# A change to a kernel

A Trainium2 kernel in raw Bass. Each change is traced through the code before it is run; then its result is given, and at the end why.

## The inputs

From the reference program:

~~~python
kernel_name = 'mk_decoder_preln_d1_seqx_r8_6ef2df'
~~~

The reference program's inputs, by name, type and shape:

~~~text
x: float32 [8, 256, 128]
ctx_1024: float32 [8, 1601, 128]
mask_Bx1x1xS2_ff0: float32 [8, 1, 1, 1601]
L0_attn_Wq: float32 [128, 128]
L0_attn_Wk: float32 [128, 128]
L0_attn_Wv: float32 [128, 128]
L0_attn_Wo: float32 [128, 128]
L0_attn_rel_emb: float32 [32, 16]
L0_xattn_cq_w: float32 [128, 128]
L0_xattn_cq_b: float32 [128]
L0_xattn_ck_w: float32 [128, 128]
L0_xattn_ck_b: float32 [128]
L0_xattn_cv_w: float32 [128, 128]
L0_xattn_cv_b: float32 [128]
L0_xattn_co_w: float32 [128, 128]
L0_xattn_co_b: float32 [128]
L0_xattn_co_g: float32 [128]
L0_xattn_co_be: float32 [128]
L0_xattn_sq_w: float32 [128, 128]
L0_xattn_sq_b: float32 [128]
L0_xattn_sk_w: float32 [128, 128]
L0_xattn_sk_b: float32 [128]
L0_xattn_sv_w: float32 [128, 128]
L0_xattn_sv_b: float32 [128]
L0_xattn_so_w: float32 [128, 128]
L0_xattn_so_b: float32 [128]
L0_xattn_so_g: float32 [128]
L0_xattn_so_be: float32 [128]
L0_xattn_fi_w: float32 [128, 512]
L0_xattn_fi_b: float32 [512]
L0_xattn_fo_w: float32 [512, 128]
L0_xattn_fo_b: float32 [128]
L0_xattn_fo_g: float32 [128]
L0_xattn_fo_be: float32 [128]
L0_ffn_w_gate: float32 [128, 8]
L0_ffn_w_gate_up: float32 [8, 128, 1024]
L0_ffn_w_down: float32 [8, 512, 128]
~~~

## The kernel

This version passes the check below. Parts that the changes do not touch are left out, as marked.

~~~python
import numpy as np
import concourse.bass as bass
from concourse import mybir
from contextlib import ExitStack
F32 = mybir.dt.float32
F32R = mybir.dt.float32r
BF16 = mybir.dt.bfloat16
U32 = mybir.dt.uint32
I32 = mybir.dt.int32
ALU = mybir.AluOpType
ACT = mybir.ActivationFunctionType
AX = mybir.AxisListType
B, S, D = 8, 256, 128
H, HD = 16, 8
NCTX = 1601
TOK = B * S
NT = TOK // 128
QT = S // 128
PAIRS = H // 2
HALF, ROW_TERMS, ROW_MASK = 64, 3, 51
SELF_ROWS, CROSS_ROWS = 51, 54
# ... lines 22 to 37 left out
CTX_TILES = (NCTX + 127) // 128
LAST_BATCH = B - 1
MASK_COLS, MASK_REST = divmod(B * NCTX, 128)
# ... lines 41 to 61 left out
class Build:
# ... lines 63 to 67 left out
    def sb(self, name, shape, dt=F32, stack=None):
        self.names += 1
        return (stack or self.stack).enter_context(self.nc.sbuf_tensor(f"{name}_{self.names}", shape, dt))
    def sem(self, name, stack):
# ... lines 72 to 74 left out
        self.sems.append(self.nc.alloc_semaphore(f"{name}_{self.names}"))
        return self.sems[-1]
    def lasting(self, name, stack):
        self.names += 1
        s = self.nc.alloc_semaphore(f"{name}_{self.names}")
# ... lines 80 to 85 left out
def allocate(k):
    nc = k.nc
    k.X = k.sb("X", [128, NT, D])
# ... lines 89 to 107 left out
    k.HALF = k.sb("HALF", [128, NT])
    k.BANK = [k.stack.enter_context(nc.psum_tensor(f"bank{i}", [128, 512], F32)) for i in range(8)]
    k.RING = [bank[:, :] for bank in k.BANK]
    k.PO, k.PX = k.BANK[6], k.BANK[7]
    def dram(name, shape, dt):
        return nc.dram_tensor(name, shape, dt, kind="Internal")
# ... lines 114 to 117 left out
    k.dC = dram("ctx_k_parts", [B, 2, 4 * HD + 3, PAIRS, NCTX], BF16)
# ... lines 119 to 123 left out
    k.dMask = dram("mask_parts", [3, B * NCTX], BF16)
ROW = {n: i for i, n in enumerate(["cv_b", "co_b", "co_g", "co_be", "sv_b", "so_b", "so_g", "so_be",
# ... lines 126 to 130 left out
def zeros(k, shape, ones=False):
    return bass.AP(tensor=k.ins["fills"].tensor, offset=int(ones) * (TOK // 2),
                   ap=[[0, n] for n in shape] + [[1, TOK // 2]])
# ... lines 134 to 143 left out
def load_queries(k, sp, n, c, sem, pairs=slice(0, PAIRS), halves=(0, 1)):
    load_terms(k, sp, k.dQ[n], k.QP, RUNS_Q, c, sem, pairs, halves)
def load_keys(k, sp, n, c, sem, pairs=slice(0, PAIRS), halves=(0, 1)):
    load_terms(k, sp, k.dK[n], k.KP, RUNS_K, c, sem, pairs, halves)
# ... lines 148 to 154 left out
def load_terms(k, sp, dram, rows, runs, c, sem, pairs, halves):
    tokens = slice(512 * c, 512 * (c + 1))
    for s in halves:
        r = HALF * s + ROW_TERMS
# ... lines 159 to 162 left out
def store_terms(sp, dram, parts, c, sem):
    for s in range(2):
        sp.dma_start(dram.ap()[s].rearrange("(a d) p n -> (d p) a n", a=3)[:, :, 512 * c:512 * (c + 1)],
                     parts[HALF * s:HALF * (s + 1), :, 512 * c:512 * (c + 1)]).then_inc(sem, 16)
NTILES = CTX_TILES
def batch_of(g):
    return divmod(g, PAIRS)
def head_sums(k, bank, slot_of, b, kinds=(0, 1)):
# ... lines 171 to 186 left out
def join_and_measure(k, v, g, out, projected, other, sems):
    added, stats, meanvar, eps_added = sems
    nc, four = k.nc, slice(4 * g, 4 * g + 4)
# ... lines 190 to 199 left out
def root(k, pl, g, eps_added, rstd):
    four = slice(4 * g, 4 * g + 4)
    pl.wait_ge(eps_added, g + 1)
    k.nc.gpsimd.tensor_tensor(k.RSTD[:, four], k.RSTD[:, four], k.HALF[:, four], ALU.pow).then_inc(rstd, 1)
class Front:
# ... lines 205 to 208 left out
    def __init__(self, k, st):
# ... lines 210 to 221 left out
        self.REST = k.sb("rest", [H, NREL], stack=st)
# ... lines 223 to 298 left out
    def scalar(self, act):
        k, nc, I = self.k, self.k.nc, self.k.ins
# ... lines 301 to 309 left out
        nc.scalar.copy(self.REST[:, :], k.RING[0][0:H, 0:NREL]).then_inc(self.table_taken, 1)
# ... lines 311 to 345 left out
    def vector(self, v):
        k, nc = self.k, self.k.nc
        nc.vector.memset(self.MASK[:, MASK_COLS:], 0.0).then_inc(self.mask_cleared, 1)
        def measure(g):
            v.wait_ge(self.x_in[g], 16)
            for t in range(4 * g, 4 * g + 4):
                nc.vector.bn_stats(k.STAT[:, t, :], k.X[:, t, :]).then_inc(self.stats, 1)
# ... lines 353 to 358 left out
        def normalise(g):
            v.wait_ge(self.rstd, g + 1)
            for t in range(4 * g, 4 * g + 4):
                nc.vector.tensor_scalar(k.Y[:, t, :], k.X[:, t, :], k.MV[:, t, 0:1], k.RSTD[:, t:t + 1],
# ... lines 363 to 374 left out
        split_parts(v, nc.vector, self.table_split, 0, [self.FPARTS[:, a, 0:NREL] for a in range(3)], self.REST[:, :])
# ... lines 376 to 388 left out
        what, c = self.ITEMS[i]
# ... lines 390 to 393 left out
    def gpsimd(self, pl):
        k, nc = self.k, self.k.nc
        def find_root(g):
            four = slice(4 * g, 4 * g + 4)
            pl.wait_ge(self.eps_added, g + 1)
            nc.gpsimd.tensor_tensor(k.RSTD[:, four], k.RSTD[:, four], k.HALF[:, four], ALU.pow).then_inc(self.rstd, 1)
        nc.gpsimd.memset(self.FPARTS[:, :, NREL:PITCH], 0.0).then_inc(self.pad_set, 1)
        nc.gpsimd.memset(k.HALF[:, :], -0.5).then_inc(self.half_set, 1)
# ... lines 402 to 419 left out
    def wait_for_tables(self, eng, p):
        for n, pairs in enumerate(self.GROUPS):
# ... lines 422 to 428 left out
        what, c = self.ITEMS[i]
# ... lines 430 to 432 left out
    def sync(self, sp, qk_in, sums):
        k, I = self.k, self.k.ins
        x = I["x"].rearrange("b (q p) d -> p (b q) d", p=128)
        for g in range(4):
            sp.dma_start(k.X[:, 4 * g:4 * g + 4, :], x[:, 4 * g:4 * g + 4, :]).then_inc(self.x_in[g], 16)
        sp.dma_start(self.ANTI, I["constants"][:, 128:256]).then_inc(self.anti_in, 16)
        sp.wait_ge(self.mask_cleared, 1)
        rest = 128 * MASK_COLS
        for dst, src in [(self.BROW[0:1, :, :], I["column_b"].unsqueeze(0)), (self.QKW, I["qk_w"].rearrange("w p n -> p w n")),
                         (self.MASK[:, 0:MASK_COLS], bass.AP(tensor=I["mask"].tensor, offset=0,
                                                             ap=[[MASK_COLS, 128], [1, MASK_COLS]])),
                         (self.MASK[0:1, MASK_COLS:], bass.AP(tensor=I["mask"].tensor, offset=rest,
# ... lines 445 to 447 left out
        for s in range(2):
            fill_group(k, sp, k.QP, HALF * s, False, slice(0, 512), self.rows_set)
            fill_group(k, sp, k.KP, HALF * s, True, slice(0, 512), self.rows_set)
        sp.wait_ge(self.table_taken, 1)
        sp.dma_start(k.dF.ap()[:, 0:NREL], self.F).then_inc(self.sums_stored, 16)
        def load_tables(n):
            heads = slice(2 * self.GROUPS[n][0], 2 * self.GROUPS[n][-1] + 2)
# ... lines 455 to 458 left out
        def load_sums(n):
            heads = slice(2 * self.GROUPS[n][0], 2 * self.GROUPS[n][-1] + 2)
# ... lines 461 to 472 left out
        early, late = slice(0, PAIRS // 2), slice(PAIRS // 2, PAIRS)
# ... lines 474 to 487 left out
        for c in range(1, 4):
            for s in range(2):
                tokens = slice(512 * c, 512 * (c + 1))
                fill_group(k, sp, k.QP, HALF * s, False, tokens, self.rows_rest)
                fill_group(k, sp, k.KP, HALF * s, True, tokens, self.rows_rest)
# ... lines 493 to 500 left out
        def place_mask(b):
            for s in range(2):
                src = bass.AP(tensor=flat.tensor, offset=b * NCTX, ap=[[0, PAIRS], [B * NCTX, 3], [1, NCTX]])
# ... lines 504 to 527 left out
class Middle:
# ... lines 529 to 558 left out
            nc.tensor.matmul(k.RING[4 + i % 4], k.WQK[:, WQ["S"] + (what == "k"), :], k.XT[:, 512 * c:512 * (c + 1)],
                             start=True, stop=True).then_inc(self.made, 1)
# ... lines 561 to 633 left out
        what, c = self.ITEMS[i]
# ... lines 635 to 646 left out
    def prepare(self, i):
        k = self.k
        x, row, four = (k.Y, "so_b", slice(4 * i, 4 * i + 4)) if i < 4 else (k.X, "fo_be", slice(4 * i - 16, 4 * i - 12))
# ... lines 650 to 652 left out
        what, c = self.ITEMS[i]
# ... lines 654 to 656 left out
    def sync(self, sp, qk_in, sums):
        k = self.k
        take, spread, give, place = sums
        for s in range(2):
            fill_rows(k, sp, k.QP, HALF * s, False, self.rows_set)
# ... lines 662 to 664 left out
        for pairs, done in ((slice(0, PAIRS // 2), self.first_in), (slice(PAIRS // 2, PAIRS), self.rest_in)):
# ... lines 666 to 685 left out
def phase_self(k, name):
# ... lines 687 to 689 left out
    GRAIN, PM, SCORE = [k.BANK[0], k.BANK[1], k.PX], k.BANK[2], k.BANK[3:6]
# ... lines 691 to 715 left out
    turn = {x: n for n, x in enumerate(turns)}
    def grain_bank(what, n):
        return GRAIN[turn[what, n] % 3]
    with ExitStack() as st:
# ... lines 720 to 730 left out
        MG = k.sb("MG", [128, 3, 2, 2, QT], stack=st)
        MN = k.sb("MN", [128, 3, 2, 2, QT], stack=st)
# ... lines 733 to 775 left out
        def copy_maxima(copy, eng, u, heads, done):
            b, p = batch_of(2 * u)
            eng.wait_ge(m_turned, u + 1)
            for s in heads:
                rows = slice(HALF * s, HALF * s + 3)
                last = copy(k.QP[rows, p:p + 2, b * S:(b + 1) * S],
# ... lines 782 to 784 left out
        def _(pe):
# ... lines 786 to 793 left out
            def half(s):
                return slice(HALF * s, HALF * s + SELF_ROWS)
            def wait_for_grain(u, i):
                b, p = batch_of(2 * u + i // 2)
# ... lines 798 to 807 left out
            def grain_product(u, i, bank, qt):
                b, p = batch_of(2 * u + i // 2)
                a, rows = b * S + 128 * qt, half(1 - i % 2)
                last = nc.tensor.matmul(bank[:, S * qt:S * (qt + 1)], k.QP[rows, p, a:a + 128],
                                        k.KP[rows, p, b * S:(b + 1) * S], start=True, stop=True)
                if qt == QT - 1:
                    last.then_inc(grain_made, 1)
            def grain(u, i):
                if u < 2:
                    bank = wait_for_grain(u, i)
                    for qt in range(QT):
                        grain_product(u, i, bank, qt)
            def scores(u, i):
                n, s = 4 * u + i, i % 2
                b, p = batch_of(2 * u + i // 2)
# ... lines 823 to 827 left out
                for c in range(4 if bias else 0):
                    table = k.U[:, 2 * p + s, 0:S]
                    both = bass.AP(tensor=table.tensor, offset=table.offset + 224 - 32 * c,
                                   ap=[table.ap[0], [-128, QT], [1, S]])
# ... lines 832 to 838 left out
                for t in range(QT):
                    a = b * S + 128 * t
                    last = nc.tensor.matmul(bank[:, S * t:S * (t + 1)], k.KP[half(s), p, a:a + 128],
                                            k.QP[half(s), p, b * S:(b + 1) * S], start=not bias,
                                            stop=(not bias or t == QT - 1), skip_group_check=bias)
                    if t == QT - 1:
                        last.then_inc(s_ready, 1)
                    if u + 2 < UNITS:
                        grain_product(u + 2, i, ahead, t)
            def values(u, i):
# ... lines 849 to 853 left out
                for t in range(QT):
                    for c in range(4):
                        b, p = batch_of(2 * u + c // 2)
                        last = nc.tensor.matmul(k.PO[32 * c:32 * c + HD + 1, 0:S],
                                                k.VPS[:, QT * b + t, 2 * p + c % 2, :],
                                                PT[(4 * u + c) % 8][:, S * t:S * (t + 1)],
                                                start=(t == 0), stop=(t == QT - 1), skip_group_check=True)
                last.then_inc(pv_done, 1)
            def max_rows(u, i):
# ... lines 863 to 870 left out
                for pair in range(2):
                    for s in range(2):
                        for q in range(QT):
                            c = S * pair + 128 * q
                            last = nc.tensor.transpose(out[HALF * s:HALF * s + 3, c:c + 128],
# ... lines 876 to 892 left out
        def _(act):
# ... lines 894 to 912 left out
        def _(v):
            front.vector(v)
            def maxima(u, i):
# ... lines 916 to 931 left out
                if bias:
                    nc.vector.memset(TOUCH[0:1, n % 2:n % 2 + 1], 0.0)
                    for q in range(QT):
                        last = nc.vector.tensor_tensor_reduce(
                            out=JUNK[:, 2 * (n % 2) + q, :], in0=bank[:, S * q:S * (q + 1)],
                            in1=k.UQ[:, 2 * p + s, 128 * q:128 * q + S][:, ::-1], scale=1.0, scalar=-3.0e38,
                            op0=ALU.add, op1=ALU.max, accum_out=MG[:, u % 3, j, s, q:q + 1])
                    last.then_inc(grain_read, 1)
                else:
                    nc.vector.tensor_reduce(MN[:, u % 3, j, s, :], bank[:, :].rearrange("p (q n) -> p q n", q=QT),
                                            AX.X, ALU.max, negate=True).then_inc(grain_read, 1)
            def negate(u, i):
                v.wait_ge(grain_read, 4 * u + 4)
                if u >= 3:
                    v.wait_ge(max_split, 4 * (u - 2))
                nc.vector.tensor_scalar(MN[:, u % 3, :, :, :], MG[:, u % 3, :, :, :], -1.0, None,
                                        ALU.mult).then_inc(neg_ready, 1)
            def reciprocals(b, i):
                v.wait_ge(sums_in, 16 * (b + 1))
                if b > 0:
                    v.wait_ge(rec_out, 16 * b)
                nc.vector.reciprocal(SUMS[:, 1, :], SUMS[:, 0, :]).then_inc(compact_done, 1)
            def scale(b, i):
                v.wait_ge(rec_in, 16 * (b + 1))
                v.wait_ge(sums_turned, b + 1)
                nc.vector.tensor_tensor(k.CAT[:, b * S:(b + 1) * S], grain_bank("c", b)[:, 0:S], REC,
                                        ALU.mult).then_inc(sums_done, 1)
            def divide_last(b, i):
                bank = grain_bank("c", b)
                v.wait_ge(sums_turned, b + 1)
                v.wait_ge(sums_done, b)
                nc.vector.reciprocal(REC, bank[:, S:2 * S]).then_inc(rec_done, 1)
                v.wait_ge(rec_done, 1)
                nc.vector.tensor_tensor(k.CAT[:, b * S:(b + 1) * S], bank[:, 0:S], REC,
                                        ALU.mult).then_inc(sums_done, 1)
            actions = {"g": maxima, "r": reciprocals, "c": scale, "e": divide_last}
            if bias:
                actions["neg"] = negate
            else:
                actions["m"] = lambda u, i: copy_maxima(nc.vector.tensor_copy, v, u, (1,), m_rows_second)
            run(dve_plan, actions)
        @block.gpsimd
        def _(pl):
            front.gpsimd(pl)
            nc.gpsimd.memset(ZERO[:, :], 0.0).then_inc(zero_made, 1)
            pl.wait_ge(zero_made, 1)
            def copy(out, x):
                return nc.gpsimd.tensor_tensor(out, x, ZERO[:, :].broadcast_to(list(x.shape)), ALU.add)
            def split_maxima(u, i):
                if bias:
                    pl.wait_ge(neg_ready, u + 1)
                else:
                    pl.wait_ge(grain_read, 4 * u + 4)
                if u >= 3:
                    pl.wait_ge(m_turned, u - 2)
                x = MN[:, u % 3, :, :, :].rearrange("p j s q -> p (j s q)")
                parts = [MP[:, u % 3, :, a] for a in range(3)]
                copy(parts[0], x).then_inc(max_split, 1)
                pl.wait_ge(max_split, 4 * u + 1)
                nc.gpsimd.tensor_tensor(x, x, parts[0], ALU.subtract).then_inc(max_split, 1)
                pl.wait_ge(max_split, 4 * u + 2)
                copy(parts[1], x).then_inc(max_split, 1)
                pl.wait_ge(max_split, 4 * u + 3)
                nc.gpsimd.tensor_tensor(parts[2], x, parts[1], ALU.subtract).then_inc(max_split, 1)
                if not bias and UNITS // 2 <= u < UNITS // 2 + 8:
                    front.prepare(u - UNITS // 2)
            run(pool_plan, {"split": split_maxima})
# ... lines 999 to 1007 stand in the diff
    plan = []
    for j in range(T):
        t = j + LEAD
        plan.append(("s", t % T, t // T))
        if t % T == T - 2:
            plan.append(("h", T - 1, t // T))
        if j in (5, 10) and rounds:
            plan.append(rounds[j // 10])
        if j == 1 and p < 3:
            plan.append((("e", "r", "c")[p], 0, 0))
        if j in bursts:
            if bursts[j] == 1:
                plan.append(("m", 0, 1))
# ... lines 1021 to 1028 stand in the diff
            half = 1 - i % 2 if i < NTILES - 1 else 0
        if what == "g":
            order.append((rest[half] or rest[1 - half]).pop(0))
            half = 1 - half
    return order
def cross_steps(actions):
    for step in range(-2, B * PAIRS + 1):
        b, p = divmod(step, PAIRS)
        for what, i, ahead in cross_plan(p):
            if what not in actions:
                continue
            if what in ("T", "K", "V"):
                if 0 <= b < LAST_BATCH:
                    actions[what](b + 1, i)
            elif what in "rc":
                if 0 < b < B:
                    actions[what](b - 1, i)
            elif what == "e":
                if b == B:
                    actions[what](b - 1, i)
            elif 0 <= step + ahead < B * PAIRS:
                actions[what](step + ahead, i)
def cross_ring():
    turns = [(what, 0, i) for what in "TKV" for i in range(4)]
    cross_steps({what: lambda unit, i, what=what: turns.append((what, unit, i)) for what in "smceTKV"})
# ... lines 1054 to 1064 stand in the diff
    GRAIN, RING = k.BANK[0:4], [k.BANK[4], k.BANK[5], k.PX]
    NG = len(GRAIN)
    TURNS = cross_ring()
    turn = {x: n for n, x in enumerate(TURNS)}
    def bank_of(what, unit, i):
        return RING[turn[what, unit, i] % 3]
    fours = [list(range(t, min(t + 4, T))) for t in range(0, T, 4)]
    LOADS = 16 * 2 * 3
    Q_LOADS = 16 * 2 * len(RUNS_Q)
    with ExitStack() as st:
        VP = [k.sb(f"VP{i}", [128, T, H, HD + 1], stack=st) for i in range(2)]
        own = k.sb("PT", [128, NP - 2, 2 * S], stack=st)
        xt = k.XT[:, :].rearrange("p (r n) -> p r n", r=4)
        PT = [own[:, i, :] for i in range(NP - 2)] + [xt[:, 2, :], xt[:, 3, :]]
        KF = xt[:, 0:2, :]
        OT = k.sb("OT", [128, NO, S], stack=st)
        MG = k.sb("MG", [128, 4, 4, 4], stack=st)
        MN = k.sb("MN", [128, 4, 4], stack=st)
        MP = k.sb("MP", [128, 4, 4, 3], BF16, stack=st)
        REC = k.sb("REC", [128, S], stack=st)
        SUMS = k.sb("SUMS", [128, 4, SEGMENT], stack=st)
        ZERO = k.sb("ZERO", [128, 1], stack=st)
        CN = k.sb("CN", [128, T, D], stack=st)
        CT = k.sb("CT", [128, T * 128], stack=st)
        KPARTS = k.sb("KPARTS", [128, 3, N], BF16, stack=st)
        KF0 = OT[:, 0:4, :].rearrange("p (c j) n -> p c (j n)", c=2)
        QF = k.CAT[:, :].rearrange("p (c n) -> p c n", c=4)
        QPARTS = own[:, :, :].bitcast(BF16).rearrange("p r n -> p (r n)").rearrange("p (a n) -> p a n", a=3)
        def sem(n):
            return k.sem(n, st)
        m_ready, m_read = sem("m_ready"), sem("m_read")
        neg_ready, max_split, m_turned, m_rows = sem("neg_ready"), sem("max_split"), sem("m_turned"), sem("m_rows")
        s_ready, exp_done, pv_done = sem("s_ready"), sem("exp_done"), sem("pv_done")
        o_read, sums_turned, rec_done, sums_done = sem("o_read"), sem("sums_turned"), sem("rec_done"), sem("sums_done")
        sums_out, sums_in, sums_added = sem("sums_out"), sem("sums_in"), sem("sums_added")
        compact_done, rec_out, rec_in = sem("compact_done"), sem("rec_out"), sem("rec_in")
        qk_in = [sem(f"qk_in{c}") for c in range(4)]
        vp_set, zero_made, psum_cleared = sem("vp_set"), sem("zero_made"), sem("psum_cleared")
        ctx_in, ctx_turned, ctx_t_taken = sem("ctx_in"), sem("ctx_turned"), sem("ctx_t_taken")
        k_made, k_taken, k_split, k_stored = sem("k_made"), sem("k_taken"), sem("k_split"), sem("k_stored")
        v_made, v_taken = sem("v_made"), sem("v_taken")
        k_first, q_made, q_taken, q_stored = sem("k_first"), sem("q_made"), sem("q_taken"), sem("q_stored")
        q_split = [sem("q_split_first"), sem("q_split_rest")]
        rows_set, late_in, first_half = sem("rows_set"), sem("late_in"), sem("first_half")
        k_rest, projected, added, stats, meanvar = (sem(n) for n in ("k_rest", "projected", "added", "stats", "meanvar"))
        eps_added, rstd, normed, y_turned, x_taken = (sem(n) for n in
                                                      ("eps_added", "rstd", "normed", "y_turned", "x_taken"))
        kp_in = [sem(f"kp_in{p}") for p in range(PAIRS)]
        block = st.enter_context(nc.Block())
        @block.tensor
        def _(pe):
            def take_bank(what, unit, i):
                n = turn[what, unit, i]
                if n >= 3:
                    old, a, j = TURNS[n - 3]
                    if old == "s":
                        pe.wait_ge(exp_done, T * a + j + 1)
                    elif old == "m":
                        pe.wait_ge(m_rows, a + 1)
                    elif old in "ce":
                        pe.wait_ge(sums_done, a + 1)
                    elif old == "T":
                        pe.wait_ge(ctx_t_taken, 4 * a + j + 1)
                    elif old == "K":
                        pe.wait_ge(k_taken, 4 * a + j + 1)
                    else:
                        pe.wait_ge(v_taken, 4 * a + j + 1)
                return RING[n % 3]
# ... lines 1133 to 1140 stand in the diff
                    pe.wait_ge(rows_set, 16 * 12)
                    pe.wait_ge(q_taken, 4)
                if p == 0 and u == 0 and b % 2 == 0:
# ... lines 1144 to 1151 stand in the diff
                    pe.wait_ge(m_rows, g + 1)
                if i == T - 1:
                    pe.wait_ge(first_half, g + 1)
                    tile_product(g, i, 1, bank_of("s", g, i), 1).then_inc(s_ready, 1)
                    return
                bank = take_bank("s", g, i)
                tile_product(g, i - i % 2, i % 2, bank, 0)
                tile_product(g, i - i % 2 + 1, i % 2, bank, 1).then_inc(s_ready, 1)
            def tile_product(g, t, s, bank, at):
                b, p = batch_of(g)
                half = slice(HALF * s, HALF * s + CROSS_ROWS)
                return nc.tensor.matmul(bank[0:rows[t], S * at:S * (at + 1)], k.KP[half, p, 128 * t:128 * t + rows[t]],
                                        k.QP[half, p, b * S:(b + 1) * S], start=True, stop=True)
            def last_tile(g, i):
                tile_product(g, i, 0, take_bank("s", g, i), 0).then_inc(first_half, 1)
            def values(g, i):
                b, p = batch_of(g)
                pe.wait_ge(exp_done, T * g + V_BURSTS[i][-1] + 1)
                if i == 0:
                    if g > 0:
                        pe.wait_ge(o_read, g)
                    if p == 0:
                        pe.wait_ge(v_taken, 4 * (b + 1))
                for t in V_BURSTS[i]:
                    for s in range(2):
                        n, at = (t - t % 2 + s, t % 2) if t < T - 1 else (t, s)
                        spans = [(t % 2, 0, S)] if t < T - 1 else [(0, 0, S // 2), (1, S // 2, S // 2)]
                        for half, q, w in spans:
                            c = 2 * half + s
                            last = nc.tensor.matmul(k.PO[32 * c:32 * c + HD + 1, q:q + w],
                                                    VP[b % 2][0:rows[t], t, 2 * p + s, :],
                                                    PT[(T * g + n) % NP][0:rows[t], S * at + q:S * at + q + w],
                                                    start=(t < 2), stop=(t >= T - 3), skip_group_check=True)
                last.then_inc(pv_done, 1)
            def max_rows(g, i):
                pe.wait_ge(max_split, 4 * (g + 1))
                out = take_bank("m", g, i)[:, :].bitcast(BF16)
                for j in range(4):
                    r = HALF * (j // 2)
                    last = nc.tensor.transpose(out[r:r + 3, 128 * (j % 2):128 * (j % 2 + 1)], MP[:, g % 4, j, :],
                                               k.IDB[:, :])
                last.then_inc(m_turned, 1)
            def batch_values(b, i):
                pe.wait_ge(o_read, PAIRS * (b + 1))
                head_sums(k, take_bank("c", b, i), lambda g: OT[:, g % NO, :], b, (0,)).then_inc(sums_turned, 1)
            def last_values(b, i):
                pe.wait_ge(o_read, PAIRS * (b + 1))
                head_sums(k, take_bank("e", b, i), lambda g: OT[:, g % NO, :], b).then_inc(sums_turned, 1)
            def turn_context(b, i):
                if i == 0:
                    pe.wait_ge(ctx_in, 32 * (b + 1))
                bank = take_bank("T", b, i)
                for j, t in enumerate(fours[i]):
                    m = rows[t]
                    last = nc.tensor.transpose(bank[:, 128 * j:128 * j + m], CN[0:m, t, :], k.ID[0:m, 0:m])
                last.then_inc(ctx_turned, 1)
            def make_keys(b, i):
                if i == 0:
                    pe.wait_ge(ctx_t_taken, 4 * (b + 1))
                bank = take_bank("K", b, i)
                a, w = chunks[i]
                nc.tensor.matmul(bank[:, 0:w], k.WQK[:, WQ["C"] + 1, :], CT[:, a:a + w],
                                 start=True, stop=True).then_inc(k_made, 1)
            def make_values(b, i):
                bank = take_bank("V", b, i)
                for j, t in enumerate(fours[i]):
# ... lines 1218 to 1221 left out
            prepare = {"T": turn_context, "K": make_keys, "V": make_values}
            def project_self(g):
                for j in range(4):
                    t = 4 * g + j
                    last = nc.tensor.matmul(GRAIN[g][:, 128 * j:128 * (j + 1)], k.CAT[:, 128 * t:128 * (t + 1)],
                                            k.WVO[:, 1, :], start=True, stop=True)
                last.then_inc(projected, 1)
            def turn_normed(g):
                pe.wait_ge(added, g + 1)
                pe.wait_ge(normed, 4 * (g + 1))
                for j in range(4):
                    last = nc.tensor.transpose(GRAIN[g][:, 128 * j:128 * (j + 1)], k.Y[:, 4 * g + j, :], k.ID[:, :])
                last.then_inc(y_turned, 1)
            def make_queries(g):
                pe.wait_ge(x_taken, g + 1)
                nc.tensor.matmul(GRAIN[g][:, :], k.WQK[:, WQ["C"], :], k.XT[:, 512 * g:512 * (g + 1)],
# ... lines 1238 to 1260 left out
            cross_steps({"s": scores, "h": last_tile, "g": grain, "v": values, "m": max_rows, "c": batch_values,
                         "e": last_values, "T": turn_context, "K": make_keys, "V": make_values})
        @block.scalar
        def _(act):
            def exponentials(g, t):
                n = T * g + t
                act.wait_ge(s_ready, n + 1)
                if n >= NP:
                    old, tile = divmod(n - NP, T)
                    act.wait_ge(pv_done, NV * old + burst_of[tile] + 1)
                nc.scalar.activation(PT[n % NP][0:rows[t], :], bank_of("s", g, t)[0:rows[t], :],
                                     ACT.Exp).then_inc(exp_done, 1)
            def place_maxima(g, i):
                b, p = batch_of(g)
                act.wait_ge(m_turned, g + 1)
                for s in range(2):
                    half_m = slice(HALF * s, HALF * s + 3)
                    last = nc.scalar.copy(k.QP[half_m, p, b * S:(b + 1) * S],
                                          bank_of("m", g, i)[:, :].bitcast(BF16)[half_m, 0:S])
                last.then_inc(m_rows, 1)
            def read_sums(g, i):
                act.wait_ge(pv_done, NV * (g + 1))
                if g >= NO:
                    act.wait_ge(sums_turned, (g - NO) // PAIRS + 1)
                    act.wait_ge(sums_out, 16 * PAIRS * ((g - NO) // PAIRS + 1))
                nc.scalar.copy(OT[:, g % NO, :], k.PO[:, 0:S]).then_inc(o_read, 1)
            def take_turned(b, i):
                act.wait_ge(ctx_turned, 4 * b + i + 1)
                w = min(512, N - 512 * i)
                nc.scalar.copy(CT[:, 512 * i:512 * i + w], bank_of("T", b, i)[:, 0:w]).then_inc(ctx_t_taken, 1)
            def take_keys(b, i):
                act.wait_ge(k_made, 4 * b + i + 1)
                if b > 1 or i >= 2 and b == 1:
                    act.wait_ge(k_split, 4 * (4 * (b - 1) + i - 1))
                a, w = chunks[i]
                nc.scalar.activation(KF[:, i % 2, 0:w], bank_of("K", b, i)[:, 0:w], ACT.Identity,
                                     bias=k.COLS[:, COL["ck"]:COL["ck"] + 1]).then_inc(k_taken, 1)
            def take_first_keys(i):
                act.wait_ge(k_made, i + 1)
                if i >= 2:
                    act.wait_ge(k_first, 3 * (i - 1))
                a, w = chunks[i]
                for out in (KF0[:, i % 2, 0:w], KPARTS[:, SLOT_K[0], a:a + w]):
                    last = nc.scalar.activation(out, bank_of("K", 0, i)[:, 0:w], ACT.Identity,
                                                bias=k.COLS[:, COL["ck"]:COL["ck"] + 1])
                last.then_inc(k_taken, 1)
            def take_normed(g):
                act.wait_ge(y_turned, g + 1)
                nc.scalar.copy(k.XT[:, 512 * g:512 * (g + 1)], GRAIN[g][:, :]).then_inc(x_taken, 1)
            def take_queries(g):
                act.wait_ge(q_made, g + 1)
                for out in (QF[:, g, :], QPARTS[:, SLOT_Q[0], 512 * g:512 * (g + 1)]):
                    last = nc.scalar.activation(out, GRAIN[g][:, :], ACT.Identity, scale=SCALE,
                                                bias=k.COLS[:, 8 + COL["cq"]:9 + COL["cq"]])
                last.then_inc(q_taken, 1)
            for i in range(4):
                take_turned(0, i)
            take_normed(0)
            take_first_keys(0)
            take_queries(0)
            take_first_keys(1)
            take_normed(1)
            take_queries(1)
            take_first_keys(2)
            take_first_keys(3)
            for g in range(2, 4):
                take_normed(g)
                take_queries(g)
            act.wait_ge(q_stored, 32 * 4)
            act.wait_ge(k_first, 6)
            act.wait_ge(k_rest, 6)
            cross_steps({"s": exponentials, "m": place_maxima, "o": read_sums, "T": take_turned, "K": take_keys})
        @block.vector
        def _(v):
# ... lines 1335 to 1346 stand in the diff
                    v.wait_ge(max_split, 4 * (g - 3))
                nc.vector.tensor_reduce(MN[:, g % 4, :], MG[:, g % 4, :, :], AX.X, ALU.max,
                                        negate=True).then_inc(neg_ready, 1)
            def reciprocals(b, i):
                v.wait_ge(sums_in, 32 * (b + 1))
                nc.vector.tensor_tensor(SUMS[:, 2, :], SUMS[:, 0, :], SUMS[:, 1, :], ALU.add).then_inc(sums_added, 1)
                v.wait_ge(sums_added, b + 1)
                if b > 0:
                    v.wait_ge(rec_out, 16 * b)
                nc.vector.reciprocal(SUMS[:, 3, :], SUMS[:, 2, :]).then_inc(compact_done, 1)
            def scale(b, i):
                v.wait_ge(rec_in, 16 * (b + 1))
                v.wait_ge(sums_turned, b + 1)
                nc.vector.tensor_tensor(k.CAT[:, b * S:(b + 1) * S], bank_of("c", b, i)[:, 0:S], REC[:, :],
                                        ALU.mult).then_inc(sums_done, 1)
            def divide_last(b, i):
                bank = bank_of("e", b, i)
                v.wait_ge(sums_turned, b + 1)
                v.wait_ge(sums_done, b)
                nc.vector.reciprocal(REC[:, :], bank[:, S:2 * S]).then_inc(rec_done, 1)
                v.wait_ge(rec_done, 1)
                nc.vector.tensor_tensor(k.CAT[:, b * S:(b + 1) * S], bank[:, 0:S], REC[:, :],
                                        ALU.mult).then_inc(sums_done, 1)
            def take_values(b, i):
                bank = bank_of("V", b, i)
                v.wait_ge(v_made, 4 * b + i + 1)
                if i == 0 and b >= 2:
                    v.wait_ge(pv_done, NV * PAIRS * (b - 1))
                for j, t in enumerate(fours[i]):
                    m = rows[t]
                    last = nc.vector.tensor_tensor(VP[b % 2][0:m, t, :, 0:HD],
                                                   bank[0:m, 128 * j:128 * (j + 1)].rearrange("p (h d) -> p h d", h=H),
                                                   k.ROWS[0:m, ROW["cv_b"], :].rearrange("p (h d) -> p h d", h=H),
                                                   ALU.add)
                last.then_inc(v_taken, 1)
            def measure(g):
                v.wait_ge(projected, g + 1)
                join_and_measure(k, v, g, k.X, GRAIN[g][:, :], k.X, (added, stats, meanvar, eps_added))
            def normalise(g):
                v.wait_ge(rstd, g + 1)
                for t in range(4 * g, 4 * g + 4):
                    nc.vector.tensor_scalar(k.Y[:, t, :], k.X[:, t, :], k.MV[:, t, 0:1], k.RSTD[:, t:t + 1],
                                            ALU.subtract, ALU.mult).then_inc(normed, 1)
            def split_queries(g):
                v.wait_ge(q_taken, g + 1)
                split_lower(v, nc.vector, q_split[0], 3 * g,
                            [QPARTS[:, a, 512 * g:512 * (g + 1)] for a in SLOT_Q], QF[:, g, :])
            def split_first_keys(i):
                a, w = chunks[i]
                v.wait_ge(k_taken, i + 1)
                split_lower(v, nc.vector, k_first, 3 * i, [KPARTS[:, j, a:a + w] for j in SLOT_K], KF0[:, i % 2, 0:w])
            measure(0)
            measure(1)
            normalise(0)
            measure(2)
            normalise(1)
            split_queries(0)
            split_first_keys(0)
            measure(3)
            split_first_keys(1)
            normalise(2)
            split_queries(1)
            normalise(3)
# ... lines 1410 to 1415 left out
        def _(pl):
            nc.gpsimd.memset(ZERO[:, :], 0.0).then_inc(zero_made, 1)
            pl.wait_ge(zero_made, 1)
            def copy(out, x):
                return nc.gpsimd.tensor_tensor(out, x, ZERO[:, :].broadcast_to(list(x.shape)), ALU.add)
# ... lines 1421 to 1432 left out
            def split_keys(b, i):
# ... lines 1434 to 1436 left out
                a, w = chunks[i]
# ... lines 1438 to 1446 left out
            def split_first_keys(i):
                a, w = chunks[i]
# ... lines 1449 to 1468 left out
            for g in range(4):
                four = slice(4 * g, 4 * g + 4)
# ... lines 1471 to 1473 left out
        def _(sp):
            ctx = k.ins["ctx"].rearrange("b n d -> (b n) d")
            dC = k.dC.ap()
            full = NCTX // 128
            def load_context(b):
                sp.dma_start(CN[:, 0:full, :], ctx[bass.ds(b * NCTX, full * 128), :]
                             .rearrange("(t p) d -> p t d", p=128)).then_inc(ctx_in, 16)
                sp.dma_start(CN[0:rows[full], full, :],
                             ctx[bass.ds(b * NCTX + full * 128, rows[full]), :]).then_inc(ctx_in, 16)
            def store_parts(b):
# ... lines 1484 to 1488 left out
                for s in range(2):
                    half = slice(HALF * s, HALF * (s + 1))
                    sp.dma_start(dC[b, s, HD:4 * HD, :, :].rearrange("(a d) p n -> (d p) a n", a=3),
                                 KPARTS[half, :, :]).then_inc(k_stored, 16)
                    sp.dma_start(dC[b, s, 0:HD, :, :].rearrange("d p n -> (d p) n"),
                                 KPARTS[half, SLOT_K[0], :]).then_inc(k_stored, 16)
                sp.wait_ge(k_stored, 64 * (b + 1))
            def load_keys(b, p):
                for s in range(2):
                    r = HALF * s + ROW_TERMS
                    sp.dma_start(k.KP[r:r + 4 * HD, p, 0:N], dC[b, s, 0:4 * HD, p, :]).then_inc(kp_in[p], 16)
                    sp.dma_start(k.KP[r + 4 * HD:r + 6 * HD, p, 0:N],
                                 dC[b, s, 2 * HD:4 * HD, p, :]).then_inc(kp_in[p], 16)
                    sp.dma_start(k.KP[r + 6 * HD:r + 6 * HD + 3, p, 0:N],
# ... lines 1503 to 1505 left out
            def take_sums(g):
                b, p = batch_of(g)
# ... lines 1508 to 1511 left out
            def spread_sums(b):
# ... lines 1513 to 1515 left out
                for half in range(2):
                    src = bass.AP(tensor=k.dHalves.ap().tensor, offset=2 * S * half,
                                  ap=[[4 * S, PAIRS], [SEGMENT, 2 * S // SEGMENT], [1, SEGMENT]])
                    sp.dma_start(SUMS[:, half, :], src).then_inc(sums_in, 16)
# ... lines 1520 to 1536 left out
            for s in range(2):
                m, mask = HALF * s, HALF * s + ROW_MASK
                fill_rows(k, sp, k.QP, m, False, rows_set)
                fill_rows(k, sp, k.QP, mask, True, rows_set)
# ... lines 1541 to 1559 left out
            for b in range(LAST_BATCH):
# ... lines 1561 to 1566 left out
                for p in range(PAIRS):
                    sp.wait_ge(s_ready, T * (PAIRS * b + p + 1))
# ... lines 1569 to 1575 left out
def phase_tail(k):
    nc = k.nc
    with ExitStack() as st:
# ... lines 1579 to 1588 left out
        NG = NT // 4
        JOIN, TURNED, WIDE = k.RING[0:2], k.RING[2], k.RING[3:5]
        block = st.enter_context(nc.Block())
        @block.sync
        def _(sp):
# ... lines 1594 to 1602 left out
        def _(pe):
# ... lines 1604 to 1618 left out
            def widen(g):
                pe.wait_ge(taken, g + 1)
                for f in range(FT):
# ... lines 1622 to 1624 left out
                    nc.tensor.matmul(WIDE[i % 2], k.FI[:, 128 * f:128 * (f + 1)], k.XT[:, 512 * g:512 * (g + 1)],
                                     start=True, stop=True).then_inc(wide_made, 1)
            def narrow(g):
                pe.wait_ge(added, NG + g - 1)
# ... lines 1629 to 1635 left out
            def gate(g):
                pe.wait_ge(last_normed, g + 1)
                pe.wait_ge(taken, NG)
# ... lines 1639 to 1669 left out
        def _(act):
# ... lines 1671 to 1673 left out
            def take_wide(g):
                if g >= 2:
                    act.wait_ge(projected, NG + g - 1)
                for f in range(FT):
                    i = FT * g + f
                    act.wait_ge(wide_made, i + 1)
                    nc.scalar.activation(GE[:, g % 2, f, :], WIDE[i % 2], ACT.Gelu,
# ... lines 1681 to 1709 left out
        def _(v):
            def measure(n, g, x):
# ... lines 1712 to 1717 left out
                four = slice(4 * g, 4 * g + 4)
                nc.vector.tensor_scalar(k.RSTD[:, four], k.MV[:, four, 1], EPS, None, ALU.add).then_inc(eps_added, 1)
            def join(i, n, g, residual):
                four = slice(4 * g, 4 * g + 4)
# ... lines 1722 to 1738 left out
            def normalise_last(n, g):
                v.wait_ge(rstd, n + 1)
                for t in range(4 * g, 4 * g + 4):
                    last = nc.vector.tensor_scalar(k.Y[:, t, :], k.X[:, t, :], k.MV[:, t, 0:1], k.RSTD[:, t:t + 1],
                                                   ALU.subtract, ALU.mult)
                last.then_inc(last_normed, 1)
            for g in range(NG):
                join(g, g, g, k.Y)
                normalise(g, g, g, "so_g", k.Y, lambda t: k.ROWS[:, ROW["so_be"], :], normed)
            for g in range(NG):
                n = NG + 2 * g
                v.wait_ge(biased, g + 1)
                join(NG + g, n, g, RES)
                if g >= 1:
                    normalise_last(n - 1, g - 1)
                normalise(NG + g, n, g, "fo_g", k.X, lambda t: k.X[:, t, :], summed)
                v.wait_ge(summed, g + 1)
                measure(n + 1, g, k.X)
            normalise_last(3 * NG - 1, NG - 1)
        @block.gpsimd
        def _(pl):
            def find_root(n, g):
                four = slice(4 * g, 4 * g + 4)
                pl.wait_ge(eps_added, n + 1)
                nc.gpsimd.tensor_tensor(k.RSTD[:, four], k.RSTD[:, four], k.HALF[:, four], ALU.pow).then_inc(rstd, 1)
            def add_bias(g):
                four = slice(4 * g, 4 * g + 4)
# ... lines 1766 to 1769 left out
            for g in range(NG):
# ... lines 1771 to 1773 left out
            for g in range(NG):
                for n in (NG + 2 * g, NG + 2 * g + 1):
# ... lines 1776 to 1800 left out
def low_part(k, pl, i):
    e, j = divmod(i, 3)
    raw, high = weight_piece(k, e, j, 0)
    _, out = weight_piece(k, e, j, 1)
    pl.wait_ge(k.w_high, i + 1)
    k.nc.gpsimd.tensor_tensor(out, raw, high, ALU.subtract).then_inc(k.w_low, 1)
def phase_experts(k):
    nc = k.nc
    with ExitStack() as st:
# ... lines 1810 to 1880 left out
        def _(sp):
# ... lines 1882 to 1885 left out
            for c, (t0, t1) in enumerate(ENDS_AT):
                sp.dma_start(YF[:, t0:t1, :, :], rows[:, t0:t1, :, :]).then_inc(y_in[c], 16)
            out = k.out.rearrange("b (q p) d -> p (b q) d", p=128)
            for c, (t0, t1) in enumerate(ENDS_AT):
                sp.wait_ge(added, c + 1)
                sp.dma_start(out[:, t0:t1, :], k.X[:, t0:t1, :]).then_inc(out_done, 16)
            sp.wait_ge(out_done, 16 * len(ENDS_AT))
        @block.tensor
        def _(pe):
# ... lines 1895 to 1916 left out
            def up(j, e):
                pe.wait_ge(x_low, j + 1)
                for bank, free, n0, made in ((G_BANK, silu_done, 0, g_made), (U_BANK, ac_done, FF, u_made)):
                    if j >= 2:
                        pe.wait_ge(free, j - 1)
                    for n, (a, b) in enumerate(((0, 0), (0, 1), (1, 0))):
# ... lines 1923 to 1962 left out
        def _(act):
# ... lines 1964 to 1968 left out
            for c in range(2):
                half = slice(NT * c, NT * (c + 1))
                nc.scalar.activation(VALUES[:, half, 1, :], IN_TILE[:, half, :], ACT.Copy,
# ... lines 1972 to 2000 left out
        def _(v):
# ... lines 2002 to 2009 left out
            then(V.tensor_reduce(MX[:, :], lg, AX.X, ALU.max))
# ... lines 2011 to 2016 left out
            then(V.tensor_reduce(DEN[:, :], LG[:, :, :], AX.X, ALU.add))
# ... lines 2018 to 2036 left out
            then(V.tensor_reduce(TILES[:, :], OVER[:, :, :], AX.X, ALU.add))
            then(V.tensor_tensor(BEFORE[:, :, :], TILES[:, :].unsqueeze(1).broadcast_to([128, E, E]),
                                 BELOW[:, :, :], ALU.mult))
            then(V.tensor_reduce(FIRST[:, :], BEFORE[:, :, :], AX.X, ALU.add))
# ... lines 2041 to 2044 left out
            then(V.tensor_reduce(POS[:, :].rearrange("p (c t) -> p c t", c=2), PLACES[:, :, :, :], AX.X, ALU.add))
# ... lines 2046 to 2062 left out
            then(V.tensor_reduce(OWNER[:, :], PAST[:, :, :], AX.X, ALU.add))
            V.tensor_copy(OWNERI[:, :], OWNER[:, :]).then_inc(owners, 1)
            v.wait_ge(listed, 1)
            then(V.tensor_reduce(CODE[:, :], X_BANK[:, 0:2 * NS].rearrange("p (v s) -> p s v", v=2), AX.X, ALU.add))
# ... lines 2067 to 2090 left out
            def take(j):
# ... lines 2092 to 2094 left out
                V.tensor_reduce(YR[:, j % YRS, :], Y_BANK[j % 2][:, 0:2 * D].rearrange("p (a d) -> p d a", a=2),
                                AX.X, ALU.add).then_inc(y_taken, 1)
# ... lines 2097 to 2106 left out
            for c, (t0, t1) in enumerate(ENDS_AT):
                v.wait_ge(y_in[c], 16)
                for t in range(t0, t1):
                    V.scalar_tensor_tensor(out=k.X[:, t, :], in0=YF[:, t, 0, :], scalar=GATES[:, t, 0:1],
                                           in1=k.X[:, t, :], op0=ALU.mult, op1=ALU.add).then_inc(first_added, 1)
                v.wait_ge(second, t1)
                v.wait_ge(first_added, t1)
                V.tensor_tensor(k.X[:, t0:t1, :], k.X[:, t0:t1, :], YF[:, t0:t1, 1, :], ALU.add).then_inc(added, 1)
        @block.gpsimd
        def _(pl):
# ... lines 2117 to 2150 left out
def program(nc, ins, out):
    k = Build(nc, ins, out)
    with k.stack:
        allocate(k)
        with ExitStack() as st:
            k.KP = k.sb("KP", [128, PAIRS, TOK], BF16, stack=st)
            k.QP = k.sb("QP", [128, PAIRS, TOK], BF16, stack=st)
# ... lines 2158 to 2187 left out
def kernel(**inputs):
# ... lines 2189 to 2195 left out
    for name, a in data.items():
        arrays[f"in_{name}"] = a
        ins[name] = nc.dram_tensor(f"in_{name}", a.shape, _mybir.dt.from_np(a.dtype), kind="ExternalInput").ap()
# ... lines 2199 to 2202 left out
~~~

## The check

Each version is built for the chip and then run in the instruction-level simulator with its race detector on. The run must end, and the outputs must be finite and agree with the reference within bounds. A version can fail by a data race, a semaphore race, a deadlock, NaN or inf, wrong values, a read of memory that it has not written, or a refusal by the build. The simulator fills memory that was never written with NaN and refuses most reads of bytes that still belong to an earlier tile.

## Change 1, to the kernel above

~~~diff
--- before.py
+++ after.py
@@ -999,9 +999,11 @@
         @block.sync
         def _(sp):
             front.sync(sp, qk_in, (take_sums, spread_sums, give_reciprocals, place_reciprocals))
+WIDE = 512
+GRAINS = 4 * (NCTX // WIDE) + 2
 V_BURSTS = (range(0, 4), range(4, 8), range(8, NTILES))
 def cross_plan(p):
-    T, G, LEAD = NTILES, 16, 3
+    T, G, LEAD = NTILES, GRAINS, 3
     what, i = ("T", "T", "K", "K", "V", "V", None, None)[p], 2 * (p % 2)
     rounds = [(what, i, 0), (what, i + 1, 0)] if what else []
     bursts = {tiles[-1]: i for i, tiles in enumerate(V_BURSTS)}
@@ -1021,8 +1023,8 @@
             plan.append(("v", bursts[j], 0))
         plan += [("g", g, 2) for g in range(G * (j + 1) // T if j else 0, min(G, G * (j + 2) // T))]
     return plan + [("o", 0, 0), ("neg", 0, 2), ("split", 0, 2)]
-def grain_order(chunks):
-    rest = [[(s, qt, u, a, w) for qt in range(QT) for u, (a, w) in enumerate(chunks)] for s in range(2)]
+def grain_order():
+    rest = [[(s, qt, u) for qt in range(QT) for u in range(NCTX // WIDE)] + [(s, None, None)] for s in range(2)]
     order, half = [], 0
     for what, i, _ in cross_plan(PAIRS - 1):
         if what == "s":
@@ -1054,11 +1056,13 @@
     return turns
 def phase_cross(k):
     nc = k.nc
-    T, N, G = NTILES, NCTX, 16
+    T, N, G = NTILES, NCTX, GRAINS
     rows = [min(128, N - 128 * t) for t in range(T)]
     CW = (NCTX + 3) // 4
     chunks = [(c * CW, min(CW, N - c * CW)) for c in range(4)]
-    grains = grain_order(chunks)
+    grains = grain_order()
+    EDGE = WIDE * (N // WIDE)
+    REST = N - EDGE
     NV = len(V_BURSTS)
     burst_of = {t: i for i, tiles in enumerate(V_BURSTS) for t in tiles}
     NP, NO = 8, 10
@@ -1133,8 +1137,6 @@
             def grain(g, u):
                 n = G * g + u
                 b, p = batch_of(g)
-                s, qt, _, a, w = grains[u]
-                half = slice(HALF * s, HALF * s + CROSS_ROWS)
                 if n >= NG:
                     pe.wait_ge(m_read, n - NG + 1)
                 if n == 0:
@@ -1144,8 +1146,18 @@
                     pe.wait_ge(qk_in[b // 2], Q_LOADS)
                 if u == 0:
                     pe.wait_ge(kp_in[p], LOADS * (b + 1))
-                nc.tensor.matmul(GRAIN[n % NG][:, 0:w], k.QP[half, p, b * S + 128 * qt:b * S + 128 * (qt + 1)],
-                                 k.KP[half, p, a:a + w], start=True, stop=True).then_inc(m_ready, 1)
+                s, qt, chunk = grains[u]
+                if qt is not None:
+                    grain_product(g, s, qt, GRAIN[n % NG][:, :], WIDE * chunk).then_inc(m_ready, 1)
+                    return
+                for qt in range(QT):
+                    last = grain_product(g, s, qt, GRAIN[n % NG][:, REST * qt:REST * (qt + 1)], EDGE)
+                last.then_inc(m_ready, 1)
+            def grain_product(g, s, qt, out, a):
+                b, p = batch_of(g)
+                half = slice(HALF * s, HALF * s + CROSS_ROWS)
+                return nc.tensor.matmul(out, k.QP[half, p, b * S + 128 * qt:b * S + 128 * (qt + 1)],
+                                        k.KP[half, p, a:a + out.shape[1]], start=True, stop=True)
             def scores(g, i):
                 b, p = batch_of(g)
                 if i == 0:
@@ -1335,12 +1347,16 @@
             nc.vector.memset(k.PO[:, :], 0.0).then_inc(psum_cleared, 1)
             def maxima(g, u):
                 n = G * g + u
-                s, qt, chunk, a, w = grains[u]
                 if u == 0 and g >= 4:
                     v.wait_ge(neg_ready, g - 3)
                 v.wait_ge(m_ready, n + 1)
-                nc.vector.tensor_reduce(MG[:, g % 4, 2 * s + qt, chunk:chunk + 1], GRAIN[n % NG][:, 0:w],
-                                        AX.X, ALU.max).then_inc(m_read, 1)
+                s, qt, chunk = grains[u]
+                if qt is not None:
+                    out, x = MG[:, g % 4, 2 * s + qt, chunk:chunk + 1], GRAIN[n % NG][:, :]
+                else:
+                    out = MG[:, g % 4, 2 * s:2 * s + 2, N // WIDE]
+                    x = GRAIN[n % NG][:, 0:QT * REST].rearrange("p (q n) -> p q n", q=QT)
+                nc.vector.tensor_reduce(out, x, AX.X, ALU.max).then_inc(m_read, 1)
             def negate(g, i):
                 v.wait_ge(m_read, G * (g + 1))
                 if g >= 4:
~~~

### Trace

1. The diff, hunk by hunk.
 - Hunk 1: new module constants `WIDE = 512` and `GRAINS = 4 * (NCTX // WIDE) + 2`; `cross_plan` takes G from GRAINS instead of 16, so the places of "g" actions shift.
 - Hunk 2: `grain_order()` yields 3-tuples (s, qt, chunk), plus one `(s, None, None)` per half.
 - Hunk 3: `phase_cross` takes G = GRAINS and adds `EDGE`, `REST`; `chunks` stays for keys.
 - Hunk 4: `grain` on the tensor engine drops its early unpack.
 - Hunk 5: the matmul moves to `grain_product`; the remainder grain issues two matmuls into one bank of `GRAIN` with one `m_ready` increment.
 - Hunk 6: `maxima` on the vector engine writes either one column of `MG` or two strided ones; one `m_read` increment each.

2. Constants. 1601 // 512 = 3, so GRAINS = 4*3 + 2 = 14, EDGE = 1536, REST = 65. Columns 0 to 1535 fall in three chunks and 1536 to 1600 in the remainder, 65 columns. Per half the list holds 2*3 + 1 = 7 entries, and 14 over both halves. That matches G.

3. Does `cross_plan` issue each of 0..13 exactly once? T = 13, with `range(G * (j + 1) // T if j else 0, min(G, G * (j + 2) // T))`. j=0: 0 to 28//13 = 2, giving 0, 1. j=1: 2 to 42//13 = 3. j=2: 3 to 56//13 = 4. j=6: 98//13 = 7 to 112//13 = 8. j=10: 154//13 = 11 to 168//13 = 12. j=11: 156//13 = 12 to 182//13 = 14, giving 12, 13. j=12: 14 to min(14, 15), empty. Each end is the next start, so 14 actions arise without gap or repeat. `grain_order` therefore pops 14 times, and `(rest[half] or rest[1 - half])` never meets two empty lists before the fifteenth pop, which does not occur.

4. Bank rotation. n = 14*g + u. Unit 0 uses n = 0..13, unit 1 begins at n = 14 in bank 2, and the last is n = 14*127 + 13 for B*PAIRS units; since B*PAIRS is 64, that last figure is corrected to 14*63 + 13 = 895. Both engines use `GRAIN[n % NG]` with the same n. Could a bank be rewritten before it is read? The writer has `pe.wait_ge(m_read, n - NG + 1)`: at n = 14 it waits for 11 reads, that is n = 0..10, and bank 2 was last used by n = 10. That closes for a unit boundary not divisible by four. At n = 895 it waits for 892, which includes n = 891, same bank. For n = 0..3 the banks held the query projections; `pe.wait_ge(q_taken, 4)` at n = 0 covers all four, as `take_queries(3)` is the last reader.

5. Read side. `v.wait_ge(m_ready, n + 1)`: each grain gives one increment, on its only matmul or on `last` of the remainder pair. Is the first matmul of the pair finished when the second increments? The Trainium skill's TensorE page states that MATMULs start and complete in program order, so yes.

6. Two `start=True` matmuls in one bank. The second clears the has_written bits over the 2 KiB bank. Does the first one's result suffer? The PSUM page says that `first_mm` clears bits and not data, and neither product is accumulated upon afterwards. Products occupy columns 0..64 and 65..129, disjoint. The result stands. A different danger is two row tiles writing one bank at once: both products of a pair use the same s, hence the same start partition HALF*s, the same row tile. Neighbouring grains of the other half go to other banks, and a return to the same bank passes through `m_read`. Closed.

7. Operand legality. A full grain writes 512 fp32 columns = 2048 bytes, exactly one bank. The second remainder product starts at byte 65*4 = 260, a multiple of 4. The moving operand `k.KP[half, p, 1536:1601]` is bf16 at an even byte address, inside the TOK = 2048 columns. `out.shape[1]` is 512 or 65. The stationary operand is 54 rows by 128 columns, unchanged. M = 128, so all partitions that the reduction reads are written.

8. Initialised inputs. The key rows are loaded over `0:N`, N = 1601, and the reads end at 1601. `pe.wait_ge(kp_in[p], LOADS * (b + 1))` still stands before u = 0's product, because the unpack and product follow the waits. `qk_in` and `rows_set` waits likewise precede it. For reloads, `sp.wait_ge(s_ready, T * (PAIRS * b + p + 1))` refers to scores issued two steps after that unit's grains, on the same in-order engine.

9. Vector operands. For a full grain: out [128, 1], input [128, 512]. For the remainder: out `MG[:, g % 4, 2 * s:2 * s + 2, N // WIDE]` is [128, 2] with step 4, index 3 within the size of 4; the input is columns 0..129 viewed as [128, 2, 65], reduced along X to [128, 2]. Is q matched to qt? The product for qt lies at REST*qt, and the out index is 2*s + q. It matches. One PSUM input, fp32 output in SBUF, legal.

10. Is every element of `MG` written before `negate` reads it? For each 2*s + qt, columns 0, 1, 2 come from full grains and column 3 from the remainder. `v.wait_ge(m_read, G * (g + 1))` requires 14*(g+1), all grains of unit g, since DVE goes in order. Slot reuse: `v.wait_ge(neg_ready, g - 3)` at u = 0 and g >= 4, with g = 4 needing 1, the negation of unit 0. This needs u = 0 to be the first grain in the plan, and j = 0 issues 0 first. The maximum covers the same 1601 scores, so the value is that of the earlier partition.

11. Could the shifted positions build a deadlock? The tensor, scalar, vector and gpsimd engines walk `cross_steps`. At j = 11 the last grain of unit step+2 is issued, and "neg" and "split" come at the plan's end; the "m" action for unit step+1 at j = 7 uses the previous step's negation. The vector engine's "V", "r" and "c" in a plan depend on tensor work at or before the same plan position, and "g" is appended after them in each j. A grain waiting for `m_read` n-3 needs the read of a grain four places earlier, whose vector predecessors are earlier still. No cycle closes. `cross_ring` lists only "smceTKV", so ring turns do not move.

12. Names. `half` no longer exists in `grain`, and its only user moved with it to `grain_product`. `WIDE` is also assigned inside `phase_tail`, but as a local there. `chunks` remains for `make_keys`. `grain_product` is defined after `grain` in the same body but before `cross_steps` runs. Whether a left-out line reuses `EDGE`, `REST` or `grains` cannot be told; no printed line does.

13. Place maxima. ScalarE overwrites QP rows 0..2 of unit g only after `m_turned`, which follows `max_split`, `neg_ready` and all 14 reads. Every grain product of unit g, the remainder pair included, has ended by then.

14. Weighing. No fault was met in counts, banks, shapes or order. The riskiest new access is the remainder reduction over two products in one bank: it is closed by `last.then_inc(m_ready, 1)` with in-order matmul completion, and its output by the `m_read` count of 14 per unit. The forecast is that the version passes, with the left-out lines as remaining doubt.

Verdict before the run: it passes the check (chance of passing: 92 in 100).

### Result

The version passed the check. It also gave the right result on a Trainium2 chip.

## Why change 1 passed

A near version failed with a data race:

~~~text
PsumBankConflict: PSUM bank conflict (core 0): PE WRITE(bank0) and the earlier PE WRITE(bank0) both use PSUM bank 0, partitions 0-31, and nothing orders them: the earlier instruction is PE instruction #1704 and engine PE is only synchronized with PE instructions through #1700. PSUM collision: two Tensor Engine matmuls from different row tiles (stationary operands at SBUF partitions 0 and 64, tiling mode 64x128) write the same PSUM bank quadrant (partitions 0-127 and 0-127) without ordering. The PE array runs different row tiles of one tiling mode concurrently; on trn2 this is NRT error 1004 (PSUM_COLLISION) at 4 or more fp32 columns per matmul and silently wrong sums at 1-2 columns.
[cut]
~~~

From that version to this one (the hunks that bear on the fault; 2 others are left out):

~~~diff
--- before.py
+++ after.py
@@ -1025,10 +1025,10 @@
     return plan + [("o", 0, 0), ("neg", 0, 2), ("split", 0, 2)]
 def grain_order():
-    rest = [[(s, qt, u) for qt in range(QT) for u in range(NCTX // WIDE)] for s in range(2)]
+    rest = [[(s, qt, u) for qt in range(QT) for u in range(NCTX // WIDE)] + [(s, None, None)] for s in range(2)]
     order, half = [], 0
     for what, i, _ in cross_plan(PAIRS - 1):
         if what == "s":
             half = 1 - i % 2 if i < NTILES - 1 else 0
-        if what == "g" and i < GRAINS - 1:
+        if what == "g":
             order.append((rest[half] or rest[1 - half]).pop(0))
             half = 1 - half
@@ -1147,12 +1147,10 @@
                 if u == 0:
                     pe.wait_ge(kp_in[p], LOADS * (b + 1))
-                if u < G - 1:
-                    s, qt, chunk = grains[u]
+                s, qt, chunk = grains[u]
+                if qt is not None:
                     grain_product(g, s, qt, GRAIN[n % NG][:, :], WIDE * chunk).then_inc(m_ready, 1)
                     return
                 for qt in range(QT):
-                    for s in range(2):
-                        at = REST * (2 * s + qt)
-                        last = grain_product(g, s, qt, GRAIN[n % NG][:, at:at + REST], EDGE)
+                    last = grain_product(g, s, qt, GRAIN[n % NG][:, REST * qt:REST * (qt + 1)], EDGE)
                 last.then_inc(m_ready, 1)
             def grain_product(g, s, qt, out, a):
~~~

The easiest place to break was the remainder grain, where two `start=True` matmuls write one bank of `GRAIN` with nothing between them. Here `grain_order` adds one `(s, None, None)` per half, and the remainder loop runs over `qt` only. Both stationary operands of a pair therefore start at `HALF * s`: one row tile, in queue order. Their columns, 0 to 64 and 65 to 129, are disjoint, and `start=True` clears bits, not data. A later grain of either half returns to that bank only after `pe.wait_ge(m_read, n - NG + 1)`.

The near version made a single remainder grain with `for s in range(2)` inside `for qt in range(QT)`. It put four products, at partitions 0 and 64 in turn, into one bank with no wait. The message reports exactly this kind: operands at partitions 0 and 64, both writing bank 0. It does not print the source lines of the pair; two products of that loop are the likely ones. The deciding rule is in the message and in the Trainium skill's PSUM page: different row tiles of one tiling mode must not write one bank and quadrant at once, and queue order alone does not prevent it. At 65 columns per product this is the error 1004 case. The near version on a chip: not run.

The trace in hindsight. The forecast was right. Step 6 decided it: both products of a pair share s and so a row tile, and the other half returns to a bank only through `m_read`. The near version's run fails on exactly that danger.

Step 3 is false at "j=11: 156//13 = 12": G * (j + 1) is 14 * 12 = 168, and 168 // 13 is also 12, so the range 12, 13 stands. Step 4 first wrote "14*127 + 13" and corrected it there to 14 * 63 + 13 = 895. The other counts recompute correctly.

Step 12 left open whether unprinted lines reuse `EDGE`, `REST` or `grains`; the passing run settles that nothing breaks there. Step 14's closing reason, `last.then_inc(m_ready, 1)`, is weaker than step 6's row-tile reason.

To carry over. When several small matmuls of one tiling mode are packed into one PSUM bank and quadrant, check that their stationary operands start in the same row tile, or that a semaphore wait or an explicit drain separates them; disjoint columns and queue order do not protect different row tiles of one tiling mode.
